# A change to a kernel

A Trainium2 kernel in raw Bass. Each change is traced through the code before it is run; then its result is given, and at the end why.

## The inputs

From the reference program:

~~~python
kernel_name = 'mk_decoder_preln_d1_seqx_r2_efd7c8'
~~~

The reference program's inputs, by name, type and shape:

~~~text
x: float32 [4, 1024, 512]
ctx_1024: float32 [4, 1024, 512]
L0_attn_Wq: float32 [512, 512]
L0_attn_bq: float32 [512]
L0_attn_Wk: float32 [512, 512]
L0_attn_bk: float32 [512]
L0_attn_Wv: float32 [512, 512]
L0_attn_bv: float32 [512]
L0_attn_Wf: float32 [512, 512]
L0_attn_bf: float32 [512]
L0_xattn_Wq_w: float32 [512, 512]
L0_xattn_Wq_b: float32 [512]
L0_xattn_Wk_w: float32 [512, 512]
L0_xattn_Wk_b: float32 [512]
L0_xattn_Wv_w: float32 [512, 512]
L0_xattn_Wv_b: float32 [512]
L0_xattn_Wo_w: float32 [512, 512]
L0_xattn_Wo_b: float32 [512]
L0_xattn_pos_emb: float32 [32, 64]
L0_ffn_ln_g: float32 [512]
L0_ffn_ln_b: float32 [512]
L0_ffn_bn_g: float32 [512]
L0_ffn_bn_b: float32 [512]
L0_ffn_bn_mean: float32 [512]
L0_ffn_bn_var: float32 [512]
L0_ffn_Wr: float32 [512, 8]
L0_ffn_br: float32 [8]
L0_ffn_W_down: float32 [8, 512, 64]
L0_ffn_b_down: float32 [8, 64]
L0_ffn_W_up: float32 [8, 64, 512]
L0_ffn_b_up: float32 [8, 512]
~~~

## The kernel

This version passes the check below. Parts that the changes do not touch are left out, as marked.

~~~python
from contextlib import ExitStack
import concourse.bass as bass
# ... lines 3 to 8 stand in the diff
B, SEQ, D = 4, 1024, 512
ROWS = B * SEQ
ROW_TILES = ROWS // 128
KT = D // 128
HEADS, DH = 16, 32
A_HEADS = B * HEADS
A_SCALE = 8.0
E, H = 8, 64
N_LOADS = 15
EPS = 1e-5
D_HEAD = DH
NPOS = 64
QT = 128
LEVELS = [32, 16, 8, 4, 2]
NL = len(LEVELS)
PAD = 96
SCALE = 1.0 / float(DH) ** 0.5
def allocators(nc, ctx):
    sems = []
    def sb(name, shape, dt=F32):
        return ctx.enter_context(nc.sbuf_tensor(name, shape, dt))
    def ps(name, shape, dt=F32):
        return ctx.enter_context(nc.psum_tensor(name, shape, dt))
    def sem(name, at_first=0):
        sems.append((ctx.enter_context(nc.semaphore(name)), at_first))
        return sems[-1][0]
    return sb, ps, sem, sems
def open_block(nc, ctx, sems):
    def clear():
        for s, _ in sems:
            nc.gpsimd.sem_clear(s)
        nc.all_engine_barrier()
    for s, at_first in sems:
        if at_first:
            nc.gpsimd.sem_inc(s, at_first)
    nc.all_engine_barrier()
    ctx.callback(clear)
    return ctx.enter_context(nc.Block())
def slots(sem, name, at_first=1):
    return [sem(f"{name}{x}", at_first) for x in range(2)]
def dma_slots(sem, name):
    return slots(sem, name, 16)
def norm_buffers(sb, sem, name):
    t = {n: [sb(f"{name}_{n}{x}", [128, m]) for x in range(2)] for n, m in (("stats", 6), ("mv", 2), ("std", 1), ("rstd", 1))}
    for n in ("s_stats", "s_mv", "s_var", "s_std", "s_rstd"):
        t[n] = slots(sem, f"{name}_{n}")
    t["s_held"] = sem(f"{name}_held")
    return t
def norm_measure(nc, dve, t, x, j, rows):
    nc.vector.bn_stats(t["stats"][x][:, :], rows).then_inc(t["s_stats"][x], 1)
    dve.wait_ge(t["s_stats"][x], j + 2)
    dve.sem_inc(t["s_held"], 1)
    nc.vector.bn_aggr(t["mv"][x][:, :], t["stats"][x][:, :]).then_inc(t["s_mv"][x], 1)
    dve.wait_ge(t["s_mv"][x], j + 2)
    nc.vector.tensor_scalar(t["mv"][x][:, 1:2], t["mv"][x][:, 1:2], EPS, None, ALU.add).then_inc(t["s_var"][x], 1)
def norm_root(nc, act, t, x, j):
    act.wait_ge(t["s_var"][x], j + 2)
    nc.scalar.activation(t["std"][x][:, :], t["mv"][x][:, 1:2], ACT.Sqrt).then_inc(t["s_std"][x], 1)
def norm_scale(nc, dve, t, x, j, out, rows):
    dve.wait_ge(t["s_std"][x], j + 2)
    nc.vector.reciprocal(t["rstd"][x][:, :], t["std"][x][:, :]).then_inc(t["s_rstd"][x], 1)
    dve.wait_ge(t["s_rstd"][x], j + 2)
    return nc.vector.tensor_scalar(out, rows, t["mv"][x][:, 0:1], t["rstd"][x][:, 0:1], ALU.subtract, ALU.mult)
def build_memory_projections(nc, ctx_t, wk_t, bk, wv_t, bv, k_heads, v_heads):
    with ExitStack() as ctx:
        sb, ps, sem, sems = allocators(nc, ctx)
        wk, wv = (sb(f"m_w{n}", [128, KT, D]) for n in "kv")
        bk_row, bv_row = (sb(f"m_b{n}", [1, D]) for n in "kv")
        ones = sb("m_ones", [1, 512])
        tokens = sb("m_tokens", [128, KT, SEQ])
        out_sb = [sb(f"m_out{n}", [128, 512]) for n in range(4)]
        acc = [ps(f"m_acc{n}", [128, 512]) for n in range(4)]
        s_w, s_ones, s_tokens, s_used = sem("m_w"), sem("m_ones"), sem("m_tokens"), sem("m_used", 1)
        s_acc = [sem(f"m_acc{n}") for n in range(4)]
        s_sb = [sem(f"m_sb{n}", 1) for n in range(4)]
        s_out = [sem(f"m_outs{n}", 16) for n in range(4)]
        block = open_block(nc, ctx, sems)
        GROUPS = 16
        @block.sync
        def _(sp):
# ... lines 89 to 92 left out
            with sp.Fori(0, B) as b:
                sp.wait_ge(s_used, b + 1)
                sp.dma_start(tokens[:, :, :], ctx_t[bass.ds(b, 1)].rearrange("a (k p) t -> (a p) k t", p=128))\
                    .then_inc(s_tokens, 16)
                for g in range(GROUPS):
                    n = g % 4
                    sp.wait_ge(s_sb[n], 4 * b + g // 4 + 2)
                    if g < 8:
                        f, half = g // 2, g % 2
                        dst = k_heads[bass.ds(b, 1), f * 128:(f + 1) * 128, half * 512:(half + 1) * 512]
                        sp.dma_start(dst.rearrange("a p t -> (a p) t"), out_sb[n][:, :]).then_inc(s_out[n], 16)
                    else:
                        dst = v_heads[bass.ds(b * HEADS, HEADS), :, g - 8, :]
# ... lines 106 to 110 left out
        def _(pe):
            pe.wait_ge(s_w, 64)
            pe.wait_ge(s_ones, 1)
            with pe.Fori(0, B) as b:
                pe.wait_ge(s_tokens, 16 * (b + 1))
                for g in range(GROUPS):
# ... lines 117 to 127 left out
                    if g < 8:
                        mm = nc.tensor.matmul(acc[n][:, :], bk_row[:, f * 128:(f + 1) * 128], ones[:, :],
                                              start=False, stop=True)
                    else:
                        mm = nc.tensor.matmul(acc[n][:, :], ones[:, 0:128], bv_row[:, :], start=False, stop=True)
                    mm.then_inc(s_acc[n], 1)
                pe.wait_ge(s_acc[(GROUPS - 1) % 4], 4 * (b + 1))
                pe.sem_inc(s_used, 1)
# ... lines 136 to 143 left out
        def _(dve):
            nc.vector.memset(ones[:, :], 1.0).then_inc(s_ones, 1)
            drain(dve, nc.vector.tensor_copy, range(0, GROUPS, 2))
        @block.scalar
        def _(act):
            drain(act, nc.scalar.copy, range(1, GROUPS, 2))
        @block.gpsimd
        def _(pool):
            pass
def row_tile(a, j, x):
    return a[bass.ds((2 * j + x) * 128, 128), :]
def build_self_projections(nc, x_rows, wq, bq, wk, bk, wv, bv, xn_rows, q_heads, k_heads, v_heads, ident_dram):
    with ExitStack() as ctx:
        sb, ps, sem, sems = allocators(nc, ctx)
# ... lines 158 to 162 left out
        qk_sb = {n: [sb(f"s_{n}sb{x}", [DH, 2, HEADS, 64]) for x in range(2)] for n in "qk"}
# ... lines 164 to 167 left out
        s_xn, s_turn, s_xT, s_mm, s_evq, s_evk, s_evv = (
            slots(sem, f"s_s{n}") for n in ("xn", "turn", "xT", "mm", "evq", "evk", "evv"))
# ... lines 170 to 173 left out
        def _(sp):
# ... lines 175 to 179 left out
            with sp.Fori(0, ROW_TILES // 2) as j:
# ... lines 181 to 186 left out
                for x in range(2):
                    head = 4 * j + 2 * x
                    for n, dst, s_ev, s_out in (("q", q_heads, s_evq, s_outq), ("k", k_heads, s_evk, s_outk)):
                        sp.wait_ge(s_ev[x], j + 2)
                        sp.dma_start(dst[bass.ds(head, 2)].rearrange("h d t -> d h t"),
                                     qk_sb[n][x][:, :, :, :].rearrange("d h c r -> d h (c r)")).then_inc(s_out[x], 16)
                    sp.wait_ge(s_evv[x], j + 2)
                    sp.dma_start(v_heads[bass.ds(head, 2)].rearrange("h p c d -> p h (c d)"), v_sb[x][:, :, :])\
                        .then_inc(s_outv[x], 16)
            for s in (s_xnout, s_outq, s_outk, s_outv):
                for x in range(2):
                    sp.wait_ge(s[x], 16 * (ROW_TILES // 2 + 1))
        @block.vector
        def _(dve):
            nc.vector.memset(ones[:, :], 1.0).then_inc(s_ones, 1)
            with dve.Fori(0, ROW_TILES // 2) as j:
                for x in range(2):
                    dve.wait_ge(s_x[x], 16 * (j + 2))
                    norm_measure(nc, dve, norm, x, j, xt[x][:, :])
                for x in range(2):
                    dve.wait_ge(s_xnout[x], 16 * (j + 1))
                    dve.wait_ge(s_turn[x], j + 1)
                    norm_scale(nc, dve, norm, x, j, xn[x][:, :], xt[x][:, :]).then_inc(s_xn[x], 1)
                for x in range(2):
                    dve.wait_ge(s_mm[x], j + 2)
                    dve.wait_ge(s_outk[x], 16 * (j + 1))
                    for c4 in range(4):
                        ins = nc.vector.tensor_copy(
                            qk_sb["k"][x][:, :, :, :].rearrange("d h (o c) r -> d o c h r", c=4)[:, :, c4],
                            out_ps["k"][x][c4 * DH:(c4 + 1) * DH, :].rearrange("p (o h r) -> p o h r", h=2, r=64))
                    ins.then_inc(s_evk[x], 1)
                    dve.wait_ge(s_outv[x], 16 * (j + 1))
                    nc.vector.tensor_copy(v_sb[x][:, :, :], out_ps["v"][x][:, :].rearrange("p (h n) -> p h n", h=2))\
                        .then_inc(s_evv[x], 1)
        @block.scalar
        def _(act):
            with act.Fori(0, ROW_TILES // 2) as j:
                for x in range(2):
                    norm_root(nc, act, norm, x, j)
                for x in range(2):
                    act.wait_ge(s_turn[x], j + 2)
                    act.wait_ge(s_mm[x], j + 1)
                    nc.scalar.copy(xT[x][:, :], turn_ps[x][:, :, :].rearrange("p k r -> p (k r)")).then_inc(s_xT[x], 1)
                for x in range(2):
                    act.wait_ge(s_mm[x], j + 2)
                    act.wait_ge(s_outq[x], 16 * (j + 1))
                    for c4 in range(4):
                        ins = nc.scalar.copy(
                            qk_sb["q"][x][:, :, :, :].rearrange("d h (o c) r -> d o c h r", c=4)[:, :, c4],
                            out_ps["q"][x][c4 * DH:(c4 + 1) * DH, :].rearrange("p (o h r) -> p o h r", h=2, r=64))
                    ins.then_inc(s_evq[x], 1)
        @block.tensor
        def _(pe):
            pe.wait_ge(s_w, 16 * 7)
            pe.wait_ge(s_ones, 1)
            with pe.Fori(0, ROW_TILES // 2) as j:
                for x in range(2):
                    pe.wait_ge(s_xn[x], j + 2)
                    pe.wait_ge(s_xT[x], j + 1)
                    for k in range(KT):
                        mm = nc.tensor.transpose(turn_ps[x][:, k, :], xn[x][:, k * 128:(k + 1) * 128], ident[:, :])
                    mm.then_inc(s_turn[x], 1)
                for x in range(2):
                    pe.wait_ge(s_xT[x], j + 2)
                    pe.wait_ge(s_evq[x], j + 1)
                    pe.wait_ge(s_evk[x], j + 1)
                    for n in "qk":
                        for o in range(4):
                            dst = out_ps[n][x][:, o * 128:(o + 1) * 128]
                            for k in range(KT):
                                nc.tensor.matmul(dst, w[n][:, k, o * 128:(o + 1) * 128], xT[x][:, k * 128:(k + 1) * 128],
                                                 start=(k == 0), stop=False)
                            nc.tensor.matmul(dst, brow[n][:, o * 128:(o + 1) * 128], ones[:, :], start=False, stop=True)
                    pe.wait_ge(s_evv[x], j + 1)
                    for h in range(2):
                        for odd in range(2):
                            dst = out_ps["v"][x][odd * 64:(odd + 1) * 64, h * 256:(h + 1) * 256]
                            for k in range(KT):
                                nc.tensor.matmul(dst, xT[x][:, k * 128 + h * 64:k * 128 + (h + 1) * 64],
                                                 w["v"][:, k, odd * 256:(odd + 1) * 256], start=(k == 0), stop=False)
                            mm = nc.tensor.matmul(dst, ones[:, 0:64], brow["v"][:, odd * 256:(odd + 1) * 256],
                                                  start=False, stop=True)
                    mm.then_inc(s_mm[x], 1)
        @block.gpsimd
        def _(pool):
            pass
def build_self_attention(nc, q_heads, k_heads, v_heads, reach, ident_dram):
# ... lines 274 to 281 stand in the diff
        rowmax, bias, den, rden = ([sb(f"a_{n}{x}", [128, 1]) for x in range(2)] for n in ("max", "bias", "den", "rden"))
        o_sb = [sb(f"a_o{x}", [128, DH]) for x in range(2)]
        score_ps = [ps(f"a_score{x}", [128, 2, 512]) for x in range(2)]
        pt_ps = ps("a_ptps", [128, 8, QT])
        o_ps = [ps(f"a_ops{x}", [128, 512]) for x in range(2)]
        s_const = sem("a_const")
        s_qk, s_v = slots(sem, "a_qk", 0), slots(sem, "a_vload", 0)
# ... lines 289 to 294 stand in the diff
        def pairs(eng, step):
            step(0, 0)
            with eng.Fori(0, (n_pairs - 2) // 2) as j:
                step(2 * j + 1, 1)
                step(2 * j + 2, 0)
            step(last, 1)
        def early(i, n=1):
            return isinstance(i, int) and i < n
        @block.sync
        def _(sp):
# ... lines 305 to 315 stand in the diff
            pairs(sp, load)
        @block.tensor
        def _(pe):
            pe.wait_ge(s_const, 16)
# ... lines 320 to 331 stand in the diff
                pe.wait_ge(s_exp, g + 1)
                if not early(g):
                    pe.wait_ge(s_kept_a, g)
                    pe.wait_ge(s_kept_d, g)
                for c in range(8):
                    mm = nc.tensor.transpose(pt_ps[:, c, :], probs[x][:, c * 128:(c + 1) * 128], ident[:, :])
                mm.then_inc(s_turned, 1)
            def values(i, s, x):
                g = 2 * i + x
                pe.wait_ge(s_kept_a, g + 1)
                pe.wait_ge(s_kept_d, g + 1)
                if x == 0:
                    pe.wait_ge(s_v[s], 16 * (i // 2 + 1))
                if x or not early(i):
                    pe.wait_ge(s_norm, g if x else g - 1)
                for c in range(8):
                    mm = nc.tensor.matmul(o_ps[x][:, 0:DH], pt[x][:, c, :], vs[s][:, c, :], start=(c == 0), stop=(c == 7))
                mm.then_inc(s_pv, 1)
            def step(i, s):
                first, final = early(i), isinstance(i, int) and i == last
                scores(i, s, 1)
                if not first:
                    values(i - 1, 1 - s, 1)
                turn(i, 0)
                if not final:
                    scores(i + 1, 1 - s, 0)
                values(i, s, 0)
                turn(i, 1)
            scores(0, 0, 0)
            pairs(pe, step)
            values(last, 1, 1)
        @block.vector
        def _(dve):
            def peak(i, x):
                g = 2 * i + x
                dve.wait_ge(s_scored, g + 1)
                nc.vector.tensor_reduce(rowmax[x][:, :], score_ps[x][:, :, :], AX.XY, ALU.max).then_inc(s_max, 1)
                if not early(i):
                    dve.wait_ge(s_exp, g - 1)
                dve.wait_ge(s_max, g + 1)
                nc.vector.tensor_scalar(bias[x][:, :], rowmax[x][:, :], -A_SCALE, None, ALU.mult).then_inc(s_bias, 1)
            def keep(i, x):
                g = 2 * i + x
                dve.wait_ge(s_turned, g + 1)
                if not early(i):
                    dve.wait_ge(s_pv, g - 1)
                nc.vector.tensor_copy(pt[x][:, 0:4, :], pt_ps[:, 0:4, :]).then_inc(s_kept_d, 1)
            def norm(i, x):
                g = 2 * i + x
                dve.wait_ge(s_exp, g + 1)
                if x or not early(i):
                    dve.wait_ge(s_norm, g if x else g - 1)
                nc.vector.reciprocal(rden[x][:, :], den[x][:, :]).then_inc(s_rden, 1)
                dve.wait_ge(s_pv, g + 1)
                dve.wait_ge(s_rden, g + 1)
                dve.wait_ge(s_out[x], 32 * i + 16)
                nc.vector.tensor_scalar(o_sb[x][:, :], o_ps[x][:, 0:DH], rden[x][:, 0:1], None, ALU.mult).then_inc(s_norm, 1)
            def step(i, s):
                first, final = early(i), isinstance(i, int) and i == last
                peak(i, 1)
                keep(i, 0)
                if not first:
                    norm(i - 1, 1)
                if not final:
                    peak(i + 1, 0)
                keep(i, 1)
                norm(i, 0)
            peak(0, 0)
            pairs(dve, step)
            norm(last, 1)
        @block.scalar
        def _(act):
            def expo(i, x):
                g = 2 * i + x
                act.wait_ge(s_bias, g + 1)
                if not early(i):
                    act.wait_ge(s_turned, g - 1)
                    act.wait_ge(s_rden, g - 1)
                nc.scalar.activation(probs[x][:, :], score_ps[x][:, :, :].rearrange("p a b -> p (a b)"), ACT.Exp,
                                     bias=bias[x][:, :], scale=A_SCALE, accum_out=den[x][:, :]).then_inc(s_exp, 1)
            def keep(i, x):
                g = 2 * i + x
                act.wait_ge(s_turned, g + 1)
                if not early(i):
                    act.wait_ge(s_pv, g - 1)
                nc.scalar.copy(pt[x][:, 4:8, :], pt_ps[:, 4:8, :]).then_inc(s_kept_a, 1)
            def send(i, x):
                g = 2 * i + x
                act.wait_ge(s_norm, g + 1)
                for half in range(2):
                    act.dma_start(reach(i, x, half), o_sb[x][half * 64:(half + 1) * 64, :]).then_inc(s_out[x], 16)
            def step(i, s):
                first, final = early(i), isinstance(i, int) and i == last
                expo(i, 1)
                keep(i, 0)
                if not first:
                    send(i - 1, 1)
                if not final:
                    expo(i + 1, 0)
                keep(i, 1)
                send(i, 0)
            expo(0, 0)
            pairs(act, step)
            send(last, 1)
            for x in range(2):
# ... lines 437 to 443 stand in the diff
        w_f, w_q = sb("o_wf", [128, KT, D]), sb("o_wq", [128, KT, D])
        bf_row, bq_row = sb("o_bf", [1, D]), sb("o_bq", [1, D])
        ones, ident = sb("o_ones", [1, 128]), sb("o_ident", [128, 128])
        att, xn, xr, cn, cT, x1, x1n, x1T, q_sb = ([sb(f"o_{n}{x}", [128, D]) for x in range(2)] for n in (
            "att", "xn", "xr", "cn", "cT", "x1", "x1n", "x1T", "qsb"))
        turn_ps, f_ps, turn2_ps, q_ps = ([ps(f"o_{n}{x}", [128, KT, 128]) for x in range(2)] for n in ("tps", "fps", "t2ps", "qps"))
        s_w, s_ones = sem("o_w"), sem("o_ones")
        s_sum, s_cn, s_turn, s_cT, s_f, s_x1, s_x1n, s_turn2, s_x1T, s_q, s_qsb = (
            slots(sem, f"o_s{n}") for n in ("sum", "cn", "turn", "cT", "f", "x1", "x1n", "turn2", "x1T", "q", "qsb"))
        s_att, s_xr, s_x1out, s_qout = (dma_slots(sem, f"o_s{n}") for n in ("att", "xr", "x1out", "qout"))
        n1, n2 = norm_buffers(sb, sem, "o_n1"), norm_buffers(sb, sem, "o_n2")
        block = open_block(nc, ctx, sems)
        @block.sync
        def _(sp):
            sp.dma_start(ident[:, :], ident_dram).then_inc(s_w, 16)
            for dst, a in ((w_f, wf), (w_q, wq_t)):
                sp.dma_start(dst[:, :, :], a.rearrange("(k p) n -> p k n", p=128)).then_inc(s_w, 16)
            for dst, a in ((bf_row, bf), (bq_row, bq)):
                sp.dma_start(dst[:, :], a.rearrange("(a n) -> a n", a=1)).then_inc(s_w, 16)
            with sp.Fori(0, ROW_TILES // 2) as j:
                for x in range(2):
                    sp.wait_ge(s_cn[x], j + 1)
                    sp.dma_start(att[x][:, :], row_tile(ctx_rows, j, x)).then_inc(s_att[x], 16)
                    sp.dma_start(xn[x][:, :], row_tile(xn_rows, j, x)).then_inc(s_att[x], 16)
                    sp.wait_ge(s_x1[x], j + 1)
                    sp.dma_start(xr[x][:, :], row_tile(x_rows, j, x)).then_inc(s_xr[x], 16)
                for x in range(2):
                    sp.wait_ge(s_x1[x], j + 2)
                    sp.dma_start(row_tile(x1_rows, j, x), x1[x][:, :]).then_inc(s_x1out[x], 16)
                for x in range(2):
                    sp.wait_ge(s_qsb[x], j + 2)
                    t = 2 * j + x
                    dst = q_heads[bass.ds(t // 8, 1), :, bass.ds((t % 8) * 128, 128)]
                    sp.dma_start(dst.rearrange("a (o p) t -> (a p) o t", p=128),
                                 q_sb[x][:, :].rearrange("p (o t) -> p o t", o=4)).then_inc(s_qout[x], 16)
            for s in (s_x1out, s_qout):
                for x in range(2):
                    sp.wait_ge(s[x], 16 * (ROW_TILES // 2 + 1))
        @block.vector
        def _(dve):
            nc.vector.memset(ones[:, :], 1.0).then_inc(s_ones, 1)
            with dve.Fori(0, ROW_TILES // 2) as j:
                for x in range(2):
                    dve.wait_ge(s_att[x], 32 * (j + 1) + 16)
                    nc.vector.tensor_tensor(att[x][:, :], att[x][:, :], xn[x][:, :], ALU.add).then_inc(s_sum[x], 1)
                    dve.wait_ge(s_sum[x], j + 2)
                    norm_measure(nc, dve, n1, x, j, att[x][:, :])
                for x in range(2):
                    dve.wait_ge(s_turn[x], j + 1)
                    norm_scale(nc, dve, n1, x, j, cn[x][:, :], att[x][:, :]).then_inc(s_cn[x], 1)
                for x in range(2):
                    dve.wait_ge(s_f[x], j + 2)
                    dve.wait_ge(s_xr[x], 16 * (j + 2))
                    dve.wait_ge(s_x1out[x], 16 * (j + 1))
                    nc.vector.tensor_tensor(x1[x][:, :], f_ps[x][:, :, :].rearrange("p k n -> p (k n)"), xr[x][:, :], ALU.add)\
                        .then_inc(s_x1[x], 1)
                    dve.wait_ge(s_x1[x], j + 2)
                    norm_measure(nc, dve, n2, x, j, x1[x][:, :])
                for x in range(2):
                    dve.wait_ge(s_turn2[x], j + 1)
                    norm_scale(nc, dve, n2, x, j, x1n[x][:, :], x1[x][:, :]).then_inc(s_x1n[x], 1)
        @block.scalar
        def _(act):
            with act.Fori(0, ROW_TILES // 2) as j:
                for x in range(2):
                    norm_root(nc, act, n1, x, j)
                for x in range(2):
                    act.wait_ge(s_turn[x], j + 2)
                    act.wait_ge(s_f[x], j + 1)
                    nc.scalar.copy(cT[x][:, :], turn_ps[x][:, :, :].rearrange("p k r -> p (k r)")).then_inc(s_cT[x], 1)
                for x in range(2):
                    norm_root(nc, act, n2, x, j)
                for x in range(2):
                    act.wait_ge(s_turn2[x], j + 2)
                    act.wait_ge(s_q[x], j + 1)
                    nc.scalar.copy(x1T[x][:, :], turn2_ps[x][:, :, :].rearrange("p k r -> p (k r)")).then_inc(s_x1T[x], 1)
                for x in range(2):
                    act.wait_ge(s_q[x], j + 2)
                    act.wait_ge(s_qout[x], 16 * (j + 1))
                    nc.scalar.copy(q_sb[x][:, :], q_ps[x][:, :, :].rearrange("p o t -> p (o t)")).then_inc(s_qsb[x], 1)
        @block.tensor
        def _(pe):
            pe.wait_ge(s_w, 16 * 5)
            pe.wait_ge(s_ones, 1)
            with pe.Fori(0, ROW_TILES // 2) as j:
                for x in range(2):
                    pe.wait_ge(s_cn[x], j + 2)
                    pe.wait_ge(s_cT[x], j + 1)
                    for k in range(KT):
                        mm = nc.tensor.transpose(turn_ps[x][:, k, :], cn[x][:, k * 128:(k + 1) * 128], ident[:, :])
                    mm.then_inc(s_turn[x], 1)
# ... lines 535 to 541 left out
                for x in range(2):
                    pe.wait_ge(s_x1n[x], j + 2)
                    pe.wait_ge(s_x1T[x], j + 1)
                    for k in range(KT):
                        mm = nc.tensor.transpose(turn2_ps[x][:, k, :], x1n[x][:, k * 128:(k + 1) * 128], ident[:, :])
                    mm.then_inc(s_turn2[x], 1)
                for x in range(2):
                    pe.wait_ge(s_x1T[x], j + 2)
                    pe.wait_ge(s_qsb[x], j + 1)
                    for o in range(4):
# ... lines 552 to 554 left out
                        mm = nc.tensor.matmul(q_ps[x][:, o, :], bq_row[:, o * 128:(o + 1) * 128], ones[:, :],
                                              start=False, stop=True)
                    mm.then_inc(s_q[x], 1)
        @block.gpsimd
        def _(pool):
            pass
def build_cope_attention(nc, n_pairs, q_heads, k_heads, v_heads, pos_emb, reach, ident_dram):
    with ExitStack() as ctx:
        sb, ps, sem, sems = allocators(nc, ctx)
        ident = sb("c_ident", [128, 128])
        emb = sb("c_emb", [D_HEAD, NPOS])
        qs = [sb(f"c_q{s}", [D_HEAD, 2, QT]) for s in range(2)]
        ks = [sb(f"c_k{s}", [D_HEAD, SEQ]) for s in range(2)]
        vs = [sb(f"c_v{s}", [128, 8, D_HEAD]) for s in range(2)]
        table = [sb(f"c_table{x}", [128, PAD]) for x in range(2)]
        gate2 = [sb(f"c_gate{x}", [128, SEQ]) for x in range(2)]
        pos = [[sb(f"c_pos{s}{x}", [128, SEQ]) for x in range(2)] for s in range(2)]
        logit = [[sb(f"c_logit{s}{x}", [128, SEQ]) for x in range(2)] for s in range(2)]
        win = [[sb(f"c_win{x}{n}", [128, 2 * SEQ]) for n in range(3)] for x in range(2)]
        base = [[sb(f"c_base{x}{l}", [128, SEQ // b]) for l, b in enumerate(LEVELS)] for x in range(2)]
        interp = [sb(f"c_interp{x}", [128, SEQ // 2, 2]) for x in range(2)]
        past1 = [sb(f"c_past1{x}", [128, SEQ // 2, 2]) for x in range(2)]
        past2 = [sb(f"c_past2{x}", [128, SEQ // 2]) for x in range(2)]
        slope = [sb(f"c_slope{x}", [128, SEQ // 2, 3]) for x in range(2)]
        bend = [sb(f"c_bend{x}", [128, SEQ // 2, 2]) for x in range(2)]
        knot = sb("c_knot", [128, 2])
        probs = [sb(f"c_probs{x}", [128, SEQ]) for x in range(2)]
        pt = sb("c_pt", [128, 8, QT])
# ... lines 583 to 588 left out
        score_ps = ps("c_score_ps", [128, 2, 512])
        table_ps = ps("c_table_ps", [128, 512])
        o_ps = ps("c_o_ps", [128, 512])
        mask_ps = ps("c_mask_ps", [128, SEQ])
        pt_ps = ps("c_pt_ps", [128, 8, QT])
        s_const = sem("c_const")
        s_qk = slots(sem, "c_qk", 0)
        s_v = slots(sem, "c_v", 0)
        s_scored = sem("c_scored")
# ... lines 598 to 621 left out
        s_held = sem("c_held")
        block = open_block(nc, ctx, sems)
        last = n_pairs - 1
        def pairs(eng, step):
            step(0, 0)
            step(1, 1)
            with eng.Fori(1, n_pairs // 2 - 1) as j:
                step(2 * j, 0)
                step(2 * j + 1, 1)
            step(last - 1, 0)
            step(last, 1)
        def early(i, n=1):
            return isinstance(i, int) and i < n
# ... lines 635 to 641 left out
        def _(sp):
            sp.dma_start(ident[:, :], ident_dram).then_inc(s_const, 16)
            sp.dma_start(emb[:, :], pos_emb).then_inc(s_const, 16)
            def load_queries(i, s):
                if not early(i, 2):
                    sp.wait_ge(s_scored, 2 * i - 2)
                head = i // 4
                sp.dma_start(qs[s][:, :, :], q_heads[bass.ds(head, 1), :, bass.ds((i % 4) * 2 * QT, 2 * QT)]
                             .rearrange("a d (x q) -> (a d) x q", x=2)).then_inc(s_qk[s], 16)
                sp.dma_start(ks[s][:, :], k_heads[bass.ds(head, 1)].rearrange("a d t -> (a d) t")).then_inc(s_qk[s], 16)
            def load_values(i, s):
                if not early(i, 2):
                    sp.wait_ge(s_pv, 2 * i - 1)
                sp.dma_start(vs[s][:, :, :], v_heads[bass.ds(i // 4, 1)].rearrange("a p c d -> (a p) c d")).then_inc(s_v[s], 16)
            def step(i, s):
# ... lines 657 to 660 left out
            pairs(sp, step)
        @block.tensor
        def _(pe):
            pe.wait_ge(s_const, 32)
            def scores(i, s, x):
                g = 2 * i + x
                if x == 0:
                    pe.wait_ge(s_qk[s], 32 * (i // 2 + 1))
                if not early(g):
                    pe.wait_ge(s_taken, g)
                for n in range(2):
                    mm = nc.tensor.matmul(score_ps[:, n, :], qs[s][:, x, :], ks[s][:, n * 512:(n + 1) * 512],
                                          start=True, stop=True)
                mm = nc.tensor.matmul(table_ps[:, 0:NPOS], qs[s][:, x, :], emb[:, :], start=True, stop=True)
                mm.then_inc(s_scored, 1)
            def turn(i, s, x):
# ... lines 677 to 679 left out
                for c in range(8):
                    mm = nc.tensor.transpose(pt_ps[:, c, :], probs[x][:, c * 128:(c + 1) * 128], ident[:, :])
                mm.then_inc(s_turned, 1)
            def values(i, s, x):
# ... lines 684 to 687 left out
                if x == 0 and not early(i):
                    pe.wait_ge(s_norm[0], i + 1)
                    pe.wait_ge(s_norm[1], i + 1)
                for c in range(8):
                    mm = nc.tensor.matmul(o_ps[:, x * D_HEAD:(x + 1) * D_HEAD], pt[:, c, :], vs[s][:, c, :],
                                          start=(c == 0), stop=(c == 7))
                mm.then_inc(s_pv, 1)
            def step(i, s):
                final = isinstance(i, int) and i == last
                for x in range(2):
                    if not early(i, 2):
# ... lines 699 to 704 left out
            pairs(pe, step)
# ... lines 706 to 710 left out
        def _(act):
            def take_gate(i, x):
                g = 2 * i + x
                act.wait_ge(s_scored, g + 1)
                if not early(i):
                    act.wait_ge(s_scan, g - 1)
                nc.scalar.activation(gate2[x][:, :], score_ps[:, :, :].rearrange("p a b -> p (a b)"), ACT.Tanh, scale=0.5 * SCALE)\
                    .then_inc(s_tabled, 1)
            def take_logits(i, s, x):
                g = 2 * i + x
                if not early(i, 2):
                    act.wait_ge(s_z, g - 3)
                nc.scalar.activation(logit[s][x][:, :], score_ps[:, :, :].rearrange("p a b -> p (a b)"), ACT.Copy, scale=SCALE)
                if not early(i):
                    act.wait_ge(s_pick, 2 * NL * (i - 1) + x + 1)
                nc.scalar.activation(table[x][:, 0:NPOS], table_ps[:, 0:NPOS], ACT.Copy).then_inc(s_taken, 1)
            def spread(i, l, x):
# ... lines 728 to 730 left out
                if not (early(i) and l == 0):
                    act.wait_ge(s_pick, at - 1)
                if l == NL - 1 and not early(i):
# ... lines 734 to 736 left out
                if l == 0:
                    if early(i) and x == 0:
                        act.wait_ge(s_pad, 5)
                    src = table[x][:, 0:2 * b].unsqueeze(1).to_broadcast([128, SEQ // b, 2 * b])
                    nc.scalar.activation(out, src, ACT.Copy).then_inc(s_copy, 1)
                else:
                    src = window(l - 1, x)[:, :, 0:2 * b].unsqueeze(2).to_broadcast([128, SEQ // b // 2, 2, 2 * b])
# ... lines 744 to 768 left out
            def step(i, s):
                final = isinstance(i, int) and i == last
                for l in range(NL):
                    for x in range(2):
                        spread(i, l, x)
                    if l == 0 and not early(i):
                        for x in range(2):
                            past(i - 1, x)
                    if l == 1 and not early(i, 2):
                        for x in range(2):
                            expo(i - 2, x)
                    if l in (2, 3) and not early(i, 2):
# ... lines 781 to 784 left out
                if not early(i, 2):
# ... lines 786 to 793 left out
            pairs(act, step)
# ... lines 795 to 806 left out
        def _(dve):
# ... lines 808 to 813 left out
            def positions(i, s, x):
                g = 2 * i + x
                dve.wait_ge(s_tabled, g + 1)
                if not early(i, 2):
                    dve.wait_ge(s_w, g - 3)
                nc.vector.tensor_tensor_scan(pos[s][x][:, :], gate2[x][:, :], ones[:, 0:1].to_broadcast([128, SEQ]), 0.0,
# ... lines 820 to 827 left out
            def half_mask(i, s, l, x):
                b = LEVELS[l]
                n = SEQ // b
                if l == 0 and x == 0:
                    if not early(i):
# ... lines 833 to 839 left out
                if l == 0:
                    dve.wait_ge(s_pos[x], i + 1)
                    nc.vector.tensor_scalar(mask_ps[:, 0:n], pos[s][x][:, 0:SEQ:b], float(b), None, ALU.is_ge)\
                        .then_inc(s_mask[x], 1)
                else:
                    dve.wait_ge(s_base[x], (NL - 1) * i + l)
                    nc.vector.scalar_tensor_tensor(
                        out=mask_ps[:, 0:n].rearrange("p (j s) -> p j s", s=2), in0=starts(s, l, x)[:, :, :, 0], scalar=float(b),
                        in1=base[x][l - 1][:, :].unsqueeze(2).to_broadcast([128, n // 2, 2]),
                        op0=ALU.subtract, op1=ALU.is_ge).then_inc(s_mask[x], 1)
            def base1(i, l, x):
                b = LEVELS[l]
                n = SEQ // b
                if l == NL - 1 and not early(i):
# ... lines 854 to 862 left out
            def end_mask(i, s, l, x):
                b = LEVELS[l]
                dve.wait_ge(s_pick, 2 * NL * i + 2 * l + x)
                nc.vector.scalar_tensor_tensor(
                    out=mask_ps[:, 512:512 + SEQ // b // 2], in0=starts(s, l, x)[:, :, 1, 0], scalar=float(2 * b),
                    in1=base[x][l - 1][:, :], op0=ALU.subtract, op1=ALU.is_ge).then_inc(s_mask2[x], 1)
            def base2(i, l, x):
# ... lines 870 to 872 left out
                nc.vector.scalar_tensor_tensor(
                    out=halves(l, x)[:, :, 1], in0=mask_ps[:, 512:512 + SEQ // b // 2], scalar=float(b), in1=halves(l, x)[:, :, 1],
                    op0=ALU.mult, op1=ALU.add).then_inc(s_leaf if l == NL - 1 else s_base[x], 1)
            def pick1(i, l, x):
                b = LEVELS[l]
                n = SEQ // b
# ... lines 879 to 881 left out
                dve.sem_inc(s_held, 1)
# ... lines 883 to 890 left out
            def pick2(i, l, x):
                b, at = LEVELS[l], (NL - 1) * i + l
                n = SEQ // b
                dve.wait_ge(s_pick1[x], at)
                dve.wait_ge(s_mask2[x], at)
                dve.sem_inc(s_held, 1)
# ... lines 897 to 913 left out
            def total(i, s, x):
# ... lines 915 to 917 left out
                if not early(i):
                    dve.wait_ge(s_turned, g - 1)
                dve.sem_inc(s_held, 1)
# ... lines 921 to 929 left out
            def step(i, s):
# ... lines 931 to 933 left out
                for l in range(NL):
                    for x in range(2):
                        search(i, s, l, x)
                    if l == 2 and not early(i):
                        total(i - 1, 1 - s, 0)
                    if l == 3 and not early(i, 2):
                        for x in range(2):
                            recip(i - 2, x)
                if not early(i):
                    total(i - 1, 1 - s, 1)
            pairs(dve, step)
# ... lines 945 to 951 left out
        def _(pool):
            half = [128, SEQ // 2, 2]
            def distance(i, s, x):
                g = 2 * i + x
                pool.wait_ge(s_leaf, g + 1)
                if not early(i):
                    pool.wait_ge(s_z, g - 1)
                nc.gpsimd.tensor_tensor(interp[x][:, :, :], pos[s][x][:, :].rearrange("p (j s) -> p j s", s=2),
                                        base[x][NL - 1][:, :].unsqueeze(2).to_broadcast(half), ALU.subtract).then_inc(s_w, 1)
            def bends(i, x):
# ... lines 962 to 964 left out
                nc.gpsimd.tensor_tensor(slope[x][:, :, :], v[:, :, 1:4], v[:, :, 0:3], ALU.subtract).then_inc(s_pool, 1)
                pool.wait_ge(s_pool, 6 * g + 1)
                nc.gpsimd.tensor_tensor(bend[x][:, :, :], slope[x][:, :, 1:3], slope[x][:, :, 0:2], ALU.subtract)\
# ... lines 968 to 985 left out
            def step(i, s):
# ... lines 987 to 992 left out
            pairs(pool, step)
def build_cross_output(nc, att_rows, x1_rows, wo_t, bo, ln_g, ln_b, x2_rows, z_t, z_sums, ident_dram):
    with ExitStack() as ctx:
        sb, ps, sem, sems = allocators(nc, ctx)
# ... lines 997 to 1012 left out
        def _(sp):
# ... lines 1014 to 1018 left out
            with sp.Fori(0, B) as b:
                with sp.Fori(0, PER) as jj:
# ... lines 1021 to 1029 left out
                    for x in range(2):
                        sp.wait_ge(s_zT[x], j + 2)
                        dst = z_t[bass.ds(b, 1), :, bass.ds((2 * jj + x) * 128, 128)]
# ... lines 1033 to 1035 left out
                sp.dma_start(z_sums[bass.ds(b, 1)].rearrange("a p n -> (a p) n"), zsum[:, :]).then_inc(s_sumout, 16)
# ... lines 1037 to 1090 left out
        def _(pe):
            pe.wait_ge(s_w, 16 * 5)
            pe.wait_ge(s_ones, 1)
            with pe.Fori(0, ROW_TILES // 2) as j:
                for x in range(2):
                    pe.wait_ge(s_att[x], 16 * (j + 2))
                    pe.wait_ge(s_aT[x], j + 1)
                    for k in range(KT):
                        mm = nc.tensor.transpose(turn_ps[x][:, k, :], att[x][:, k * 128:(k + 1) * 128], ident[:, :])
                    mm.then_inc(s_turn[x], 1)
# ... lines 1101 to 1107 left out
                for x in range(2):
                    pe.wait_ge(s_z[x], j + 2)
                    pe.wait_ge(s_zT[x], j + 1)
                    for k in range(KT):
                        mm = nc.tensor.transpose(turn2_ps[x][:, k, :], z[x][:, k * 128:(k + 1) * 128], ident[:, :])
                    mm.then_inc(s_turn2[x], 1)
        @block.gpsimd
        def _(pool):
            pass
def build_experts(nc, z_sums, bn_g, bn_b, bn_mean, bn_var, wr, br, w_down, b_down, w_up, b_up, z_t, x2_rows, out_rows, ident_dram):
    with ExitStack() as ctx:
        sb, ps, sem, sems = allocators(nc, ctx)
# ... lines 1120 to 1122 left out
        cols = sb("e_cols", [128, 4, KT])
# ... lines 1124 to 1147 left out
        HALVES = SEQ // 512
        @block.sync
        def _(sp):
            one = lambda a: a.rearrange("(a n) -> a n", a=1)
            with nc.allow_non_contiguous_dma(reason="vectors of 512 as columns"):
# ... lines 1153 to 1156 left out
                loads += [(cols[:, n, :], a.rearrange("(k p) -> p k", p=128)) for n, a in enumerate((bn_g, bn_b, bn_mean, bn_var))]
# ... lines 1158 to 1161 left out
            for b in range(B):
                for n in range(HALVES):
# ... lines 1164 to 1167 left out
                    at = b * SEQ + n * 512
                    sp.dma_start(xr[n][:, :, :], x2_rows[at:at + 512, :].rearrange("(c p) n -> p c n", p=128))\
                        .then_inc(s_xr[n], 16)
                for n in range(HALVES):
                    at = b * SEQ + n * 512
# ... lines 1173 to 1184 left out
        def _(dve):
# ... lines 1186 to 1193 left out
            nc.vector.tensor_scalar(rstd[:, :], cols[:, 3, :], EPS, None, ALU.add).then_inc(s_dve, 1)
# ... lines 1195 to 1198 left out
            nc.vector.tensor_tensor(rstd[:, :], rstd[:, :], cols[:, 0, :], ALU.mult).then_inc(s_dve, 1)
            finished()
            dve.wait_ge(s_pe, 1)
            nc.vector.tensor_scalar(mean_col[:, :, :], mean_ps[:, 0:KT * B].rearrange("p (k b) -> p k b", b=B),
                                        1.0 / SEQ, None, ALU.mult).then_inc(s_dve, 1)
            finished()
            for k in range(KT):
                nc.vector.tensor_scalar(norm_col[:, k, :], mean_col[:, k, :], cols[:, 2, k:k + 1], rstd[:, k:k + 1],
                                            ALU.subtract, ALU.mult).then_inc(s_dve, 1)
                finished()
                nc.vector.tensor_scalar(norm_col[:, k, :], norm_col[:, k, :], cols[:, 1, k:k + 1], None, ALU.add).then_inc(s_dve, 1)
# ... lines 1210 to 1275 left out
        def _(pe):
            pe.wait_ge(s_in, 16 * N_LOADS)
            pe.wait_ge(s_ones, 1)
            for k in range(KT):
                for b in range(B):
                    mm = nc.tensor.matmul(mean_ps[:, k * B + b:k * B + b + 1], zs[:, b, k * 128:(k + 1) * 128], ones[:, 0:1],
                                          start=True, stop=True)
            mm.then_inc(s_pe, 1)
# ... lines 1284 to 1293 left out
            for b in range(B):
                pe.wait_ge(s_dve, steps[f"weights{b}"])
                for n in range(HALVES):
                    pe.wait_ge(s_zt[n], 16 * (b + 1))
                    pe.wait_ge(s_hsb[n], b)
                    for k in range(KT):
                        mm = nc.tensor.matmul(h_ps[n][0:H, :], wd_b[b][:, k, :], zt[n][:, k, :], start=(k == 0), stop=(k == KT - 1))
                    mm.then_inc(s_h[n], 1)
# ... lines 1302 to 1307 left out
def build_decoder_layer(nc, a):
# ... lines 1309 to 1311 left out
    qa, ka = scratch("t_qa", [A_HEADS, DH, SEQ]), scratch("t_ka", [A_HEADS, DH, SEQ])
    va, vb = scratch("t_va", [A_HEADS, 128, 8, DH]), scratch("t_vb", [B * HEADS, 128, 8, DH])
    qb, kb = scratch("t_qb", [B, D, SEQ]), scratch("t_kb", [B, D, SEQ])
    z_t, z_sums = scratch("t_zt", [B, D, SEQ]), scratch("t_zsums", [B, 128, D])
    x_rows, out_rows, ident = a["x"].rearrange("b s d -> (b s) d"), a["out"].rearrange("b s d -> (b s) d"), a["ident"]
    def self_place(i, x, half):
        row = (i // 4) * 64
        col = ((i % 4) * 2 + x) * 2 * DH + half * DH
        return ctx_rows[bass.ds(row, 64), bass.ds(col, DH)]
    def cross_place(i, x):
        head = i // 4
        row = (head // HEADS) * SEQ + ((i % 4) * 2 + x) * QT
        return att_rows[bass.ds(row, QT), bass.ds((head % HEADS) * DH, DH)]
# ... lines 1325 to 1328 left out
    build_cope_attention(nc, B * HEADS * 4, qb.rearrange("b (h d) t -> (b h) d t", d=DH),
                         kb.rearrange("b (h d) t -> (b h) d t", d=DH), vb, a["emb"], cross_place, ident)
# ... lines 1331 to 1333 left out
def lay_out(inputs):
# ... lines 1335 to 1337 left out
    evens = [g * DH + d for par in range(2) for g in range(par, HEADS, 2) for d in range(DH)]
# ... lines 1339 to 1351 left out
def kernel(**inputs):
# ... lines 1353 to 1358 left out
    aps["out"] = nc.dram_tensor("out_0", (B, SEQ, D), F32, kind="ExternalOutput").ap()
# ... lines 1360 to 1362 left out
~~~

## The check

Each version is built for the chip and then run in the instruction-level simulator with its race detector on. The run must end, and the outputs must be finite and agree with the reference within bounds. A version can fail by a data race, a semaphore race, a deadlock, NaN or inf, wrong values, a read of memory that it has not written, or a refusal by the build. The simulator fills memory that was never written with NaN and refuses most reads of bytes that still belong to an earlier tile. The race detector takes semaphore waits and drains, with what follows from them, as order. Queue order serves between TensorE's matmuls and transposes, except in the row-tile case below; on another engine it does not order a compute instruction's write after an earlier compute instruction's read, whatever the distance. It also counts as data races, when nothing orders them, two engines on one PSUM bank and 32-partition quadrant, reads included; two matmuls from different row tiles of one tiling mode into one bank and quadrant; and two Pool instructions in which different Q7 cores both read or both write the same 16 partitions, the cores being counted from each operand's start partition. A wait on an engine's compute instruction covers its earlier compute instructions. Most reads of SBUF or PSUM bytes last written under another tensor's name are refused, padding included.

## Change 1, to the kernel above

~~~diff
--- before.py
+++ after.py
@@ -3,6 +3,7 @@
 from concourse import mybir
 F32 = mybir.dt.float32
 U32 = mybir.dt.uint32
+BF16 = mybir.dt.bfloat16
 ALU = mybir.AluOpType
 ACT = mybir.ActivationFunctionType
 AX = mybir.AxisListType
@@ -274,8 +275,15 @@
     with ExitStack() as ctx:
         sb, ps, sem, sems = allocators(nc, ctx)
         ident = sb("a_ident", [128, 128])
-        qs = [sb(f"a_q{s}", [DH, 2, QT]) for s in range(2)]
-        ks = [sb(f"a_k{s}", [DH, SEQ]) for s in range(2)]
+        GROUPS = 3
+        STACK = GROUPS * DH
+        qs = [sb(f"a_q{s}", [STACK, 2, QT]) for s in range(2)]
+        ks = [sb(f"a_k{s}", [STACK, SEQ]) for s in range(2)]
+        q_all = [sb(f"a_qall{s}", [STACK, 2, QT], BF16) for s in range(2)]
+        q_top = [sb(f"a_qtop{s}", [STACK, 2, QT], BF16) for s in range(2)]
+        k_high = [sb(f"a_khigh{s}", [STACK, SEQ], BF16) for s in range(2)]
+        k_rest = [sb(f"a_krest{s}", [STACK, SEQ], BF16) for s in range(2)]
+        q_left, k_left = sb("a_qleft", [STACK, 2, QT]), sb("a_kleft", [STACK, SEQ])
         vs = [sb(f"a_v{s}", [128, 8, DH]) for s in range(2)]
         probs = [sb(f"a_probs{x}", [128, SEQ]) for x in range(2)]
         pt = [sb(f"a_pt{x}", [128, 8, QT]) for x in range(2)]
@@ -289,6 +297,7 @@
         (s_scored, s_max, s_bias, s_exp, s_turned, s_kept_a, s_kept_d, s_pv, s_rden, s_norm) = (
             sem(f"a_s{n}") for n in ("scored", "max", "bias", "exp", "turned", "kept_a", "kept_d", "pv", "rden", "norm"))
         s_out = dma_slots(sem, "a_out")
+        s_split, s_part, s_held = sem("a_split"), sem("a_part"), sem("a_held")
         block = open_block(nc, ctx, sems)
         n_pairs = A_HEADS * 4
         last = n_pairs - 1
@@ -305,11 +314,14 @@
             sp.dma_start(ident[:, :], ident_dram).then_inc(s_const, 16)
             def load(i, s):
                 if not early(i, 2):
-                    sp.wait_ge(s_scored, 2 * i - 2)
+                    sp.wait_ge(s_split, i - 1)
                 head = i // 4
-                sp.dma_start(qs[s][:, :, :], q_heads[bass.ds(head, 1), :, bass.ds((i % 4) * 2 * QT, 2 * QT)]
-                             .rearrange("a d (x q) -> (a d) x q", x=2)).then_inc(s_qk[s], 16)
-                sp.dma_start(ks[s][:, :], k_heads[bass.ds(head, 1)].rearrange("a d t -> (a d) t")).then_inc(s_qk[s], 16)
+                for g in range(GROUPS):
+                    sp.dma_start(qs[s][g * DH:(g + 1) * DH, :, :],
+                                 q_heads[bass.ds(head, 1), :, bass.ds((i % 4) * 2 * QT, 2 * QT)]
+                                 .rearrange("a d (x q) -> (a d) x q", x=2)).then_inc(s_qk[s], 16)
+                    sp.dma_start(ks[s][g * DH:(g + 1) * DH, :], k_heads[bass.ds(head, 1)].rearrange("a d t -> (a d) t"))\
+                        .then_inc(s_qk[s], 16)
                 if not early(i, 2):
                     sp.wait_ge(s_pv, 2 * i - 2)
                 sp.dma_start(vs[s][:, :, :], v_heads[bass.ds(head, 1)].rearrange("a p c d -> (a p) c d")).then_inc(s_v[s], 16)
@@ -320,12 +332,13 @@
             def scores(i, s, x):
                 g = 2 * i + x
                 if x == 0:
-                    pe.wait_ge(s_qk[s], 32 * (i // 2 + 1))
+                    pe.wait_ge(s_split, i + 1)
                 if not early(i):
                     pe.wait_ge(s_exp, g - 1)
                 for n in range(2):
-                    mm = nc.tensor.matmul(score_ps[x][:, n, :], qs[s][:, x, :], ks[s][:, n * 512:(n + 1) * 512],
-                                          start=True, stop=True)
+                    cols = slice(n * 512, (n + 1) * 512)
+                    nc.tensor.matmul(score_ps[x][:, n, :], q_all[s][:, x, :], k_high[s][:, cols], start=True, stop=False)
+                    mm = nc.tensor.matmul(score_ps[x][:, n, :], q_top[s][:, x, :], k_rest[s][:, cols], start=False, stop=True)
                 mm.then_inc(s_scored, 1)
             def turn(i, x):
                 g = 2 * i + x
@@ -437,7 +450,35 @@
                 act.wait_ge(s_out[x], 32 * n_pairs + 16)
         @block.gpsimd
         def _(pool):
-            pass
+            PARTS = 10
+            def split(i, s):
+                q0, q1, q2 = (slice(g * DH, (g + 1) * DH) for g in range(GROUPS))
+                pool.wait_ge(s_qk[s], 32 * GROUPS * (i // 2 + 1))
+                if not early(i, 2):
+                    pool.wait_ge(s_scored, 2 * i - 2)
+                if not early(i):
+                    pool.wait_ge(s_split, i)
+                pool.sem_inc(s_held, 1)
+                nc.gpsimd.tensor_copy(q_top[s][:, :, :], qs[s][:, :, :]).then_inc(s_part, 1)
+                nc.gpsimd.tensor_copy(k_high[s][:, :], ks[s][:, :]).then_inc(s_part, 1)
+                pool.wait_ge(s_part, PARTS * i + 2)
+                nc.gpsimd.tensor_tensor(q_left[:, :, :], qs[s][:, :, :], q_top[s][:, :, :], ALU.subtract).then_inc(s_part, 1)
+                nc.gpsimd.tensor_tensor(k_left[:, :], ks[s][:, :], k_high[s][:, :], ALU.subtract).then_inc(s_part, 1)
+                pool.wait_ge(s_part, PARTS * i + 4)
+                pool.sem_inc(s_held, 1)
+                nc.gpsimd.tensor_copy(k_rest[s][:, :], k_left[:, :]).then_inc(s_part, 1)
+                pool.wait_ge(s_part, PARTS * i + 5)
+                pool.sem_inc(s_held, 1)
+                nc.gpsimd.tensor_copy(q_all[s][q0], q_top[s][q0]).then_inc(s_part, 1)
+                for step, (out, rows) in enumerate(((q_all, q1), (q_top, q1), (q_all, q2))):
+                    pool.wait_ge(s_part, PARTS * i + 6 + step)
+                    pool.sem_inc(s_held, 1)
+                    nc.gpsimd.tensor_copy(out[s][rows], q_left[rows]).then_inc(s_part, 1)
+                pool.wait_ge(s_part, PARTS * i + 9)
+                nc.gpsimd.tensor_tensor(q_all[s][q2], q_left[q2], q_all[s][q2], ALU.subtract).then_inc(s_part, 1)
+                pool.wait_ge(s_part, PARTS * i + 10)
+                nc.gpsimd.tensor_tensor(k_rest[s][q2, :], k_left[q2, :], k_rest[s][q2, :], ALU.subtract).then_inc(s_split, 1)
+            pairs(pool, split)
 def build_self_output(nc, ctx_rows, xn_rows, x_rows, wf, bf, wq_t, bq, x1_rows, q_heads, ident_dram):
     with ExitStack() as ctx:
         sb, ps, sem, sems = allocators(nc, ctx)
~~~

### Trace

1. Hunks in order.
 - `BF16` is added as a dtype name.
 - `qs` and `ks` grow from 32 to 96 partitions. `q_all`, `q_top`, `k_high`, `k_rest` (bf16, two slots each) and `q_left`, `k_left` (fp32, one slot) are new.
 - Semaphores `s_split`, `s_part`, `s_held` are added, starting at 0.
 - `load`: the wait on `s_scored` becomes `s_split` at `i - 1`. Three copies of q and of k go to partitions 0, 32 and 64, adding 6*16 = 96 to `s_qk[s]`.
 - `scores`: the wait on `s_qk` becomes `s_split` at `i + 1`. There are two bf16 matmuls per bank instead of one fp32 matmul.
 - Pool, which was idle, gets `split`: eleven instructions per pair, ten incrementing `s_part` and one `s_split`.

2. Space. New or grown bytes per partition: `qs` 2*1 KiB, `ks` 2*4 KiB (byte counts unchanged, since only partitions grew), `q_all` and `q_top` 4*512 B, `k_high` and `k_rest` 4*2 KiB, `q_left` 1 KiB, `k_left` 4 KiB. That is 15 KiB of growth beside `probs` and `pt` at 16 KiB, far from the limit. PSUM is unchanged at 4 + 2 + 2 = 8 banks.

3. Does the `s_qk` count fit? Pair 0 (slot 0): 96 arrive and the wait is `32 * GROUPS * (i // 2 + 1)` = 96. Pair 1 (slot 1): 96. Pair 2 (slot 0): 192. Pair 255: 96*128 = 12288. Could increments of a later load fill in for an earlier one? Load i+2 waits `s_split >= i+1`, which follows split i, which itself waited for load i's full count. Only one load per slot is outstanding, and the wait needs all six DMAs.

4. Does `s_part` match PARTS = 10? Increments: `q_top` 1, `k_high` 2, `q_left` 3, `k_left` 4, `k_rest` 5, `q_all[q0]` 6, the loop 7, 8, 9, `q_all[q2]` subtract 10. The last instruction increments `s_split`. The waits are +2, +4, +5, +6, +7, +8, +9, +10, each equal to everything issued so far. For i = 7 they run 72 to 80 and the next split starts from 80. All increments come from one engine.

5. Pool core hazard: operands starting at partition 0, 32 and 64 are served by differently counted cores, so any unordered pair with different starts would race. Unordered neighbours are `q_top`/`k_high` (both start at 0) and `q_left`/`k_left` (both start at 0). From `k_rest` onward each instruction is preceded by a wait on its predecessor. Between splits, `pool.wait_ge(s_split, i)` requires split i-1's final instruction. The Trainium skill's GPSIMD page says consecutive Pool instructions are no barrier between cores and that a completion wait is needed; these waits supply it wherever starts differ or data depends.

6. Single-slot `q_left` and `k_left`: can split i overwrite them while split i-1 still reads? The last reader is `k_rest[s][q2, :]` subtract, which increments `s_split` to i; split i waits for exactly that. For i = 1 inside the loop the index is symbolic, so `s_split >= 1` is really waited for. Split 0 has no predecessor.

7. Reuse of the bf16 slots. Split i waits `s_scored >= 2i - 2`. Pair i-2 has g = 2i-4 and 2i-3, so after both the count is 2i-2, and the increment sits on the final matmul. For i = 2 this is 2, pair 0 done; for i = 255 it is 508, pair 253 done. For i = 1 it is 0 and slot 1 is untouched. The Pool write after the PE read is ordered.

8. Reuse of `qs` and `ks`. Load i waits `s_split >= i-1`, meaning split i-2 has finished. Its readers precede parts 2 and 4, both waited for by Pool before the final instruction. The removed `s_scored` wait protected PE reads of `qs` and `ks`, and PE no longer reads them.

9. PE side. Pair i's x = 0 scores wait `s_split >= i+1`, so split i is complete; x = 1 follows on the same queue. Is every row of the operands written? `q_all`: q0 at part 6, q1 at 7, q2 at 9 and 10. `q_top`, `k_high`, `k_rest`: full 96-row copies. No row is left stale or under another name.

10. Do the groups compute the product? `q_left` is taken from `q_top` before `(q_top, q1)` is overwritten at part 8. `q_all` = (hi, lo, lo2) against `k_high` = (hi, hi, hi). `q_top` = (hi, lo, hi) against `k_rest` = (lo, lo, lo2). The sum is (hi+lo+lo2)*khi + hi*klo + lo*klo + hi*klo2. Dropped terms, such as lo*klo2, are near 2^-26 of the product. With `A_SCALE` = 8 the exponent error stays of fp32 order.

11. Accumulation and tiling. Each bank n gets `start=True, stop=False` and then `start=False, stop=True` over the same 128 x 512 region, with nothing between them in that bank. The PSUM page of the Trainium skill says the first clears the bits and overwrites, and the second adds. K = 96 starts at partition 0, as do the K = 128 transposes, so no second row tile appears. Both operands are bf16 and the output is fp32, 512 columns, one bank. The wait `s_exp >= g-1` before rewriting `score_ps[x]` is kept.

12. Pool legality. All operands are in SBUF. Inputs and outputs of each instruction share a start partition of 0, 32 or 64. Outputs cast fp32 to bf16 elementwise, with no reduction. In-place subtracts use the same elements as input and output. `q_all[s][q0]` indexes only the partition axis, as ordinary slicing allows. The loop variable `step` shadows nothing used later in `split`.

13. Deadlock? Load 0 and load 1 need nothing, and split 0 then opens scores(0). Load 2 needs split 0 and then `s_pv >= 2`. PE's values(0, x=1) sits after scores(1, 0) and scores(1, 1), which need split 1, hence load 1, already issued. In the middle, split i waits for load i, for split i-1 and for scores of i-2. At the end, load 255 needs `s_split >= 254` and `s_pv >= 508`, reached from pairs up to 253. No cycle forms.

14. `s_held` has increments and no wait inside the block; its clear stands in the callback that runs after the block is left.

15. Weighing: the riskiest access is the partition-offset Pool chain into `q_all` and `q_top` at 32 and 64, closed by `pool.wait_ge(s_part, PARTS * i + 6 + step)` and the waits after it. Counts, slots, values and operands agree, so the forecast is that the version passes; residual doubt lies in builder rules for mixed-dtype Pool operands.

Verdict before the run: it passes the check (chance of passing: 85 in 100).

### Result

The version passed the check.

## Why change 1 passed

A near version failed with a data race:

~~~text
RaceCondition: Serialization hazard (Pool instruction with Q7 core 0 reading SBUF partitions 32-47 then Pool instruction with Q7 core 2 reading SBUF partitions 32-47): the earlier instruction is Pool instruction #12 and engine Pool is only synchronized with Pool instructions through #9 when the current instruction issues; two Q7 cores both reading, or both writing, the same 16 SBUF partitions at the same time can corrupt data and hang the Pool engine (seen on trn2 hardware). Make the Pool engine wait for the earlier instruction's completion before it issues the current one.
Earlier instruction:
[cut]
~~~

From that version to this one:

~~~diff
--- before.py
+++ after.py
@@ -467,9 +467,12 @@
                 pool.wait_ge(s_part, PARTS * i + 4)
                 pool.sem_inc(s_held, 1)
+                nc.gpsimd.tensor_copy(k_rest[s][:, :], k_left[:, :]).then_inc(s_part, 1)
+                pool.wait_ge(s_part, PARTS * i + 5)
+                pool.sem_inc(s_held, 1)
                 nc.gpsimd.tensor_copy(q_all[s][q0], q_top[s][q0]).then_inc(s_part, 1)
-                nc.gpsimd.tensor_copy(q_all[s][q1], q_left[q1]).then_inc(s_part, 1)
-                nc.gpsimd.tensor_copy(q_top[s][q1], q_left[q1]).then_inc(s_part, 1)
-                nc.gpsimd.tensor_copy(q_all[s][q2], q_left[q2]).then_inc(s_part, 1)
-                nc.gpsimd.tensor_copy(k_rest[s][:, :], k_left[:, :]).then_inc(s_part, 1)
+                for step, (out, rows) in enumerate(((q_all, q1), (q_top, q1), (q_all, q2))):
+                    pool.wait_ge(s_part, PARTS * i + 6 + step)
+                    pool.sem_inc(s_held, 1)
+                    nc.gpsimd.tensor_copy(out[s][rows], q_left[rows]).then_inc(s_part, 1)
                 pool.wait_ge(s_part, PARTS * i + 9)
                 nc.gpsimd.tensor_tensor(q_all[s][q2], q_left[q2], q_all[s][q2], ALU.subtract).then_inc(s_part, 1)
~~~

The place most at risk is Pool's reuse of partitions 32-95 under different start partitions. `k_rest[s][:, :]` copied from `k_left` starts at partition 0, so its core 2 reads 32-47; a copy from `q_left[q1]` starts at 32, so its core 0 reads 32-47.

In the near version the two `q_left[q1]` copies stood before the `k_rest` copy with no wait between. The message has core 0, then core 2, on 32-47, with the earlier instruction #12. That fits a `q_left[q1]` copy followed by the `k_rest` copy.

The passing version moves `k_rest` first and puts `pool.wait_ge(s_part, PARTS * i + 5)` after it. That wait already orders it against every later q1 and q2 copy; the loop's waits `+ 6 + step` follow. The subtracts at start 64 come after `+ 9` and `+ 10`, and the next split waits for `s_split` at `i`.

The deciding rule comes from the message and the stated check: two cores both reading, or both writing, the same 16 partitions. The tensors differ; only the partitions matter. The Trainium skill's GPSIMD page adds that consecutive Pool instructions are no barrier between cores.

The trace in hindsight. The forecast was right, and step 5 decided it: it took the cores from the start partition and found a wait before `k_rest` and before each instruction after it.

One false statement stands in step 5: "any unordered pair with different starts would race". The two must also share partitions: copies of `q_left[q1]` (32-63) and `q_left[q2]` (64-95) start differently yet touch disjoint partitions in both reads and writes. The pair that the message reports is start 32 against start 0; the `q_left[q2]` copy at start 64 clashes with the full-height `k_rest` copy in the same way. Step 12 is also too broad in "Outputs cast fp32 to bf16 elementwise": `q_left` and `k_left` are fp32, and the `q_all[s][q0]` copy is bf16 to bf16; the verdict does not rest on it.

The recounts hold: 96 per load on `s_qk[s]`, 12288 for pair 255, ten `s_part` increments, 72 to 80 for i = 7, 508 for load 255, 15 KiB of growth. The pass settles step 15's doubt about mixed-dtype Pool operands for the build and simulator; a chip was not run.

To carry over. When a change gives Pool copies of partition slices beside full-height copies, count the cores from each operand's start and require a completion wait or an explicit drain between any two with different starts whose reads, or whose writes, share 16 partitions, even of different tensors.
